# A change to a kernel

A Trainium2 kernel in raw Bass. Each change is traced through the code before it is run; then its result is given, and at the end why.

## The inputs

From the reference program:

~~~python
kernel_name = 'mk_vit_tower_d2_tok_img1024_r4_6803d2'
~~~

The reference program's inputs, by name, type and shape:

~~~text
x: float32 [16, 3, 96, 96]
L0_tok_W: float32 [768, 256]
L0_attn_fwd_Wz: float32 [4, 256, 256]
L0_attn_fwd_bz: float32 [4, 256]
L0_attn_fwd_Wh: float32 [4, 256, 256]
L0_attn_fwd_bh: float32 [4, 256]
L0_attn_bwd_Wz: float32 [4, 256, 256]
L0_attn_bwd_bz: float32 [4, 256]
L0_attn_bwd_Wh: float32 [4, 256, 256]
L0_attn_bwd_bh: float32 [4, 256]
L0_attn_fusion_W: float32 [256, 512]
L0_attn_fusion_b: float32 [256]
L0_attn_ln_gamma: float32 [256]
L0_attn_ln_beta: float32 [256]
L0_ffn_gate_w: float32 [8, 256]
L0_ffn_gate_up_proj: float32 [8, 2048, 256]
L0_ffn_down_proj: float32 [8, 256, 1024]
L1_attn_wq: float32 [8, 256, 64]
L1_attn_wk: float32 [8, 256, 64]
L1_attn_wv: float32 [8, 256, 64]
L1_attn_wo: float32 [8, 64, 256]
L1_attn_w_lr: float32 [256, 2]
L1_attn_w_target: float32 [256, 256]
L1_attn_w_gates: float32 [256, 8]
L1_attn_rms_w: float32 [256]
L1_ffn_ln1_g: float32 [256]
L1_ffn_ln1_b: float32 [256]
L1_ffn_w1: float32 [1024, 256]
L1_ffn_b1: float32 [1024]
L1_ffn_ln2_g: float32 [1024]
L1_ffn_ln2_b: float32 [1024]
L1_ffn_w2: float32 [256, 1024]
L1_ffn_b2: float32 [256]
~~~

## The kernel

This version passes the check below. Parts that the changes do not touch are left out, as marked.

~~~python
from contextlib import ExitStack
import concourse.bass as bass
from concourse import mybir
F32 = mybir.dt.float32
F32R = mybir.dt.float32r
ALU = mybir.AluOpType
ACT = mybir.ActivationFunctionType
AX_X = mybir.AxisListType.X
P = 128
B, S = 16, 36
T = B * S
H = 256
KH = H // P
NT = T // 2
TT = 96
JT = NT // TT
# ... lines 17 to 19 left out
UNITS = 4
STEPS = L * UNITS
E = 8
I = 1024
KI = I // P
HEADS, DH = 8, 64
AT = 2 * S
NAT = T // AT
EPS = 1e-5
# ... lines 29 to 31 left out
C = 192
CT = C // TT
PASSES = T // C
RUNS = (E, E * (PASSES - 1))
ROW = H + 1 + E
# ... lines 37 to 43 stand in the diff
LN_ATT = 20
# ... lines 45 to 51 stand in the diff
        def sem(name):
            return ctx.enter_context(nc.semaphore(name))
        bank = ctx.enter_context(nc.psum_tensor("bank", [P, 8, 512], F32))
        xp = sb("xp", [P, KF, T])
        wt = sb("wt", [P, KF, H])
        wg = sb("wg", [P, L, 2, 2, KH, H])
        wf = sb("wf", [P, 4, H])
        vec = sb("vec", [P, V_N])
        wr = sb("wr", [P, KH, E])
        wqkv = xp[:].rearrange("p k t -> p (k t)")[:, 0:KH * 3 * HEADS * DH].rearrange("p (k n) -> p k n", k=KH)
        wga = sb("wga", [P, KH, HEADS])
        wo = wt[:, 0:4, :]
# ... lines 64 to 66 left out
        ident = sb("ident", [P, P])
# ... lines 68 to 72 left out
        mean_i = sb("mean_i", [P, 1])
# ... lines 74 to 81 left out
        zz = [sb(f"zz{i}", [P, KH, NT]) for i in range(2)]
        aa = [sb(f"aa{i}", [P, KH, NT]) for i in range(2)]
        tt = [sb(f"tt{i}", [P, KH, NT]) for i in range(2)]
# ... lines 85 to 88 left out
        sq = [sb(f"sq{i}", [P, KH, NT]) for i in range(2)]
        stat = [sb(f"stat{i}", [TT, 6]) for i in range(2)]
# ... lines 91 to 93 left out
        rm = [sb(f"rm{i}", [TT, 6]) for i in range(2)]
        rmoe = sb("rmoe", [TT, 6])
        fbias = sb("fbias", [P, KH])
        scratch = sb("scratch", [P, max(4 * C, T)])
# ... lines 98 to 104 stand in the diff
        s_tok = sem("s_tok")
        s_h0 = sem("s_h0")
        s_mean = sem("s_mean")
        s_cen = sem("s_cen")
        s_sq = sem("s_sq")
        s_pre = sem("s_pre")
        s_st = sem("s_st")
# ... lines 112 to 118 stand in the diff
        s_zmm = sem("s_zmm"); s_hmm = sem("s_hmm")
        s_gz = sem("s_gz"); s_gt = sem("s_gt")
        s_clip = sem("s_clip"); s_edge = sem("s_edge")
# ... lines 122 to 125 left out
        s_v = sem("s_v")
        chain = [0]
        def link(dve, ins):
            chain[0] += 1
            ins.then_inc(s_v, 1)
            dve.wait_ge(s_v, chain[0])
# ... lines 132 to 138 left out
        def spread_bank(i):
            return 5 + i % 2
        def spreads(i):
            return i + 1 if i < LN_MOE else i - 1
# ... lines 143 to 154 left out
        def half(n):
            return slice(n * NT, (n + 1) * NT)
# ... lines 157 to 166 left out
        wgf = wg[:].rearrange("p l d g k n -> p (l d g k n)")
# ... lines 168 to 174 left out
        before = sb("before", [TT, TT]); not_before = sb("not_before", [TT, TT], mybir.dt.bfloat16)
        ones16 = sb("ones16", [TT, TT], mybir.dt.bfloat16)
        rone = sb("rone", [1, 1]); flag = sb("flag", [1, 1], mybir.dt.int32)
        xtok = wgf[0:TT, 0:6 * ROW].rearrange("p (j n) -> p j n", n=ROW)
        back = wgf[0:TT, 0:6 * H].rearrange("p (j n) -> p j n", n=H)
        xs = [wgf[0:TT, 1600 + i * CT * ROW:1600 + (i + 1) * CT * ROW].rearrange("p (u n) -> p u n", n=ROW) for i in range(NX)]
        yw = [wgf[0:TT, 3200 + i * CT * H:3200 + (i + 1) * CT * H].rearrange("p (u n) -> p u n", n=H) for i in range(2)]
        first = wgf[0:TT, 4232:4232 + 6 * C].rearrange("p (j c) -> p j c", c=C)
        seat_row = wgf[0:TT, 4232 + 6 * C:4232 + 7 * C]
        seat0 = sb("seat0", [TT, 6])
# ... lines 185 to 191 stand in the diff
        s_logit = sem("s_logit"); s_max = sem("s_max"); s_exp = sem("s_exp"); s_msk = sem("s_msk"); s_rank = sem("s_rank")
        s_place = sem("s_place"); s_comb = sem("s_comb"); s_xtp = sem("s_xtp"); s_xt = sem("s_xt"); s_id = sem("s_id"); s_empty = sem("s_empty")
        s_clear = sem("s_clear"); s_move = sem("s_move"); s_back = [sem(f"s_back{n}") for n in range(2)]
# ... lines 195 to 209 left out
        sc, pt = [[x[0:AT].rearrange("p k t -> p (k t)").rearrange("p (e t) -> p e t", t=AT) for x in b]
                  for b in (zz + tt[:1], aa)]
# ... lines 212 to 215 left out
        s_ptp = sem("s_ptp"); s_pt = sem("s_pt"); s_o = sem("s_o"); s_oc = sem("s_oc")
        s_wo = sem("s_wo"); s_ha = sem("s_ha")
        q1 = arena[:, 0:2048].rearrange("p (k n) -> p k n", k=KH)
        q2 = arena[:, 2048:4096].rearrange("p (k n) -> p k n", k=KI)
        w1 = wup[1][:, 0, :].rearrange("p (k n) -> p k n", k=KH)
# ... lines 221 to 240 stand in the diff
            w_rows, x_rows = [x.rearrange("(k p) n -> p k n", p=P) for x in (w_tok, patches)]
            for g, ks in enumerate(FIRST_ROWS):
                sp.dma_start(wt[:, ks, :], w_rows[:, ks, :]).then_inc(s_in[g], 16)
                sp.dma_start(xp[:, ks, half(0)], x_rows[:, ks, half(0)]).then_inc(s_in[g], 16)
            for g in range(2):
                ks = slice(3 * g, 3 * g + 3)
                sp.dma_start(xp[:, ks, half(1)], x_rows[:, ks, half(1)]).then_inc(s_in[len(FIRST_ROWS) + g], 16)
            sp.dma_start(vec[:], vecs).then_inc(s_load["vec"], 16)
            for l in range(L):
                sp.dma_start(wg[:, l], w_gru[l].rearrange("d g (k p) n -> p d g k n", p=P)).then_inc(s_load[f"wg{l}"], 16)
# ... lines 251 to 256 stand in the diff
                             empty[:, u:u + 1, :].broadcast_to([TT, E * PASSES, ROW])).then_inc(s_clear, 16)
            sp.dma_start(mixed.rearrange("(g p) n -> p g n", p=TT),
                         empty[:, 0:1, 0:H].broadcast_to([TT, (T + SPARE) // TT, H])).then_inc(s_clear, 16)
            def up_load(c, x):
                if x >= 2:
                    sp.wait_ge(ps[c]["gu"], (x - 1) * KI)
                sp.dma_start(wup[x % 2][:], w_up[x % E].rearrange("(k p) n -> p k n", p=P)).then_inc(s_upw[c][x % 2], 16)
            def down_load(c, x):
                if x >= 2:
                    sp.wait_ge(ps[c]["dmm"], x - 1)
                sp.dma_start(wdn[x % 2], w_down[x % E].rearrange("(k p) n -> p k n", p=P)).then_inc(s_dnw[c][x % 2], 16)
            def rows_load(c, x):
                if x >= NX:
                    sp.wait_ge(ps[c]["yw"], x - NX + 1)
                for u in range(CT):
                    at = x % E * T + (c + x // E) * C + u * TT
                    sp.dma_start(xs[x % NX][:, u, :], slots[at:at + TT, :]).then_inc(s_rows[c][x % NX], 16)
            up_load(0, 0)
            down_load(0, 0)
            sp.wait_ge(s_tok, 4)
            sp.dma_start(wqkv, w_qkv.rearrange("(k p) n -> p k n", p=P)).then_inc(s_load["wqkv"], 16)
            sp.dma_start(wo, w_o.rearrange("(k p) n -> p k n", p=P)).then_inc(s_load["wo"], 16)
            sp.dma_start(wga[:], w_gates.rearrange("(k p) n -> p k n", p=P)).then_inc(s_load["wga"], 16)
            up_load(0, 1)
            down_load(0, 1)
            sp.wait_ge(s_move, 16 * 12)
# ... lines 283 to 289 left out
            sp.wait_ge(s_flag, 1)
            with sp.If(sp.value_load(flag[0:1, 0:1]) > 0):
                sp.wait_ge(ps[0]["yw"], E)
# ... lines 293 to 296 left out
                for i in range(2):
                    sp.wait_ge(s_mix[1][i], 16 * CT * RUNS[1] // 2)
            for i in range(2):
                sp.wait_ge(s_mix[0][i], 16 * CT * RUNS[0] // 2)
            for n in range(2):
                sp.dma_start(back[:, n * JT:(n + 1) * JT, :],
                             mixed[n * NT:(n + 1) * NT, :].rearrange("(j p) n -> p j n", p=TT)).then_inc(s_back[n], 16)
# ... lines 304 to 310 stand in the diff
        def _(pool):
            pool.memset(zero16[:], 0.0).then_inc(s_const, 1)
            pool.memset(ident[:], 0.0).then_inc(s_const, 1)
            pool.memset(cmask[:], MASKED).then_inc(s_const, 1)
            pool.memset(half_neg[:], -0.5).then_inc(s_const, 1)
            pool.iota(ranks[:], pattern=[[-1, E], [0, 6]], base=E, channel_multiplier=0,
                      allow_small_or_imprecise_dtypes=True).then_inc(s_const, 1)
            pool.iota(first_slot[:], pattern=[[T, E], [0, 6]], base=0, channel_multiplier=0,
# ... lines 319 to 335 left out
            def power(i):
                pool.wait_ge(s_ve, i + 1)
                if 2 <= i < LN_MOE or i >= LN_MLP:
                    pool.wait_ge(s_bc, spreads(i - 2))
                n = i - LN_MOE
                root = rmoe[:, n * JT:(n + 1) * JT] if 0 <= n < 2 else rm[i % 2][:, 0:3]
                pool.tensor_tensor(root, ve[i % 2][:], half_neg[0:TT, :], ALU.pow).then_inc(s_pow, 1)
            power(LN_IN)
            def edge(s):
                at = 0 if s % 2 == 0 else S - 1
                pool.wait_ge(s_clip, s + 1)
                pool.memset(ac[:, at::S], 0.0).then_inc(s_edge, 1)
            for it in range(STEPS):
# ... lines 349 to 354 left out
                if it >= 2:
                    i = LN_GRU + it - 2
                    pool.wait_ge(s_sq, i + 1)
                    pool.tensor_tensor(sq[i % 2][:, 0, :], sq[i % 2][:, 0, :], sq[i % 2][:, 1, :], ALU.add).then_inc(s_pre, 1)
# ... lines 359 to 376 left out
            def mix(c):
                for x in range(RUNS[c]):
# ... lines 379 to 382 left out
                    for u in range(CT):
                        pool.indirect_dma_start(out=mixed, out_offset=bass.IndirectOffsetOnAxis(ap=token[i][:, u:u + 1], axis=0),
                                                in_=yw[i][:, u, :], in_offset=None, bounds_check=T + SPARE - 1,
                                                compute_op=ALU.add).then_inc(s_mix[c][i], 16)
            mix(0)
            pool.wait_ge(s_flag, 1)
            with pool.If(pool.value_load(flag[0:1, 0:1]) > 0):
                pool.wait_ge(s_mix[0][1], 16 * CT * RUNS[0] // 2)
# ... lines 391 to 402 stand in the diff
                to = sq[i % 2][:, 0, :]
                for m in range(1, KI):
                    pool.wait_ge(s_gsq, n * KI + m + 1)
                    if m > 1:
# ... lines 407 to 412 stand in the diff
            def stay_warm(count, b=7, rows=P):
                for _ in range(count):
                    pe.matmul(bank[0:rows, b, 0:NT], zero16[:, 0:rows], zero16[:], start=True, stop=True)
            def ln_mean(i, src):
                for k in range(KH):
                    last = pe.matmul(bank[:, mean_bank(i), 0:NT], avg[:], src[:, k, :], start=(k == 0), stop=(k == KH - 1))
                last.then_inc(s_mean, 1)
            def ln_square(i):
                added = LN_GRU <= i < LN_MOE - 2
                if added:
                    pe.wait_ge(s_pre, i - LN_GRU + 1)
                else:
                    pe.wait_ge(s_sq, i + 1)
                if i >= 1:
                    pe.wait_ge(s_ve, i)
                for j in range(JT):
                    for k in range(1 if added else KH):
                        last = pe.matmul(bank[0:TT, stat_bank(i), j:j + 1], sq[i % 2][:, k, j * TT:(j + 1) * TT], mean_h[:],
                                         start=(k == 0), stop=(added or k == KH - 1))
                last.then_inc(s_st, 1)
            def out_sums(i):
                pe.wait_ge(s_stc, i - LN_OUT)
                pe.wait_ge(s_gb, 1)
                for c, src in enumerate((ysum[i % 2], sq[i % 2][:, 0, :])):
                    for j in range(JT):
                        last = pe.matmul(bank[0:TT, 4, c * JT + j:c * JT + j + 1], src[:, j * TT:(j + 1) * TT], mean_i[:],
# ... lines 439 to 452 stand in the diff
                pe.wait_ge(s_load["vec"], 16)
                for k in range(4):
                    last = pe.matmul(bank[:, 4, m:m + 1], wf[:, k, m * P:(m + 1) * P], vec[:, V_BET + k % 2:V_BET + k % 2 + 1],
                                     start=(k == 0), stop=(k == 3))
                last.then_inc(s_wb, 1)
            def ln_pair(i, ready, step=1):
                for n in range(2):
                    pe.wait_ge(ready, (n + 1) * step)
                    ln_mean(i + n, h[:, :, half(n)])
# ... lines 462 to 464 left out
                pe.wait_ge(s_cen, i + 2)
# ... lines 466 to 505 left out
            def products(s, g):
# ... lines 507 to 516 left out
                for m in range(KH):
                    for k in range(KH):
                        src = xn[:, k, half(n)] if l == 0 else xx[u][:, k, :]
# ... lines 520 to 730 left out
            def scores(t):
# ... lines 732 to 736 left out
                if t == 1:
                    pe.wait_ge(s_norm, spreads(LN_ATT + 1))
                for o in range(2):
                    pe.matmul(bank[0:AT, b + o, 0:4 * AT], identb[:], cmask4[:], start=True, stop=False,
                              skip_group_check=True)
# ... lines 742 to 755 left out
            def values(t):
                pe.wait_ge(s_pt, t + 1)
                pe.wait_ge(s_vgc, t + 1)
                if t >= 1:
                    pe.wait_ge(s_oc, t)
                else:
                    pe.wait_ge(s_qkc, 16)
                for e in range(HEADS):
                    r = slice(64 * (e % 2), 64 * (e % 2) + 64)
                    last = pe.matmul(bank[r, 4, (e // 2) * AT:(e // 2 + 1) * AT],
# ... lines 766 to 791 stand in the diff
            gates()
            scores(0)
# ... lines 794 to 797 left out
            for t in range(NAT):
# ... lines 799 to 801 left out
                if t + 2 < NAT:
                    scores(t + 2)
                else:
                    project(0, t + 2 - NAT)
                if t >= 1:
                    values(t - 1)
                if t + 1 < NAT:
                    tokens(t + 1)
                turn(t)
# ... lines 811 to 830 stand in the diff
                    pe.wait_ge(s_xs, n + 1)
                if q >= 2:
                    pe.wait_ge(s_gel, q - 1)
                for k in range(KH):
                    for part in (xh[n], xl[n]):
# ... lines 836 to 855 stand in the diff
                out_sums(LN_OUT + n)
# ... lines 857 to 888 stand in the diff
                sc_.wait_ge(s_cen, i + 1)
                if i >= 2:
                    sc_.wait_ge(s_st, i - 1)
                sc_.activation(sq[i % 2][:], ln_target(i), ACT.Square).then_inc(s_sq, 1)
            def affine(i, gain, shift):
                sc_.wait_ge(s_norm, spreads(i))
                for m in range(KH):
                    if LN_GRU <= i < LN_MOE:
                        src, dst = yy[(i - LN_GRU) % UNITS][:, m, :], xx[(i - LN_GRU) % UNITS][:, m, :]
                    else:
                        src = dst = xn[:, m, half(i % 2)]
                    last = sc_.activation(dst, src, ACT.Identity, scale=vec[:, gain + m:gain + m + 1],
                                          bias=vec[:, shift + m:shift + m + 1] if shift is not None else 0.0)
# ... lines 902 to 905 left out
            sc_.wait_ge(s_load["vec"], 16)
            sc_.wait_ge(s_vconst, 7)
            for it in range(STEPS + 1):
                if it < STEPS:
# ... lines 910 to 914 left out
                    for m in range(KH):
                        last = sc_.activation(aa[it % 2][:, m, :], bank[:, m, 0:NT], ACT.Sigmoid, scale=-1.0,
                                              bias=nbz[:, c + m:c + m + 1])
# ... lines 918 to 920 left out
                if it == 2:
                    sc_.wait_ge(s_load["wf"], 16)
                    for k in range(4):
                        sc_.activation(wfs[:, k, :], wf[:, k, :], ACT.Identity,
                                       scale=vec[:, V_GAM + k % 2:V_GAM + k % 2 + 1], bias=0.0).then_inc(s_wfs, 1)
                if 0 <= it - 3 < STEPS - UNITS:
                    affine(LN_GRU + it - 3, V_GAM, V_BET)
                if it < STEPS:
# ... lines 929 to 931 left out
                    for m in range(KH):
                        last = sc_.activation(tt[it % 2][:, m, :], bank[:, 2 + m, 0:NT], ACT.Tanh,
                                              bias=vec[:, V_BH + c + m:V_BH + c + m + 1])
# ... lines 935 to 942 left out
            for j in range(6):
                if j % 2 == 0:
                    sc_.wait_ge(s_xtp, j // 2 + 1)
                last = sc_.activation(xtok[:, j, 0:H], bank[0:TT, j // 2, j % 2 * H:(j % 2 + 1) * H], ACT.Identity,
                                      scale=rmoe[:, j:j + 1], bias=0.0)
# ... lines 948 to 997 left out
            def keep_heads(q):
                n, c, m = q // 8, q % 8 // 4, q % 4
                sc_.wait_ge(s_qk, q + 1)
                sc_.activation((qt, kt)[c][:, m, half(n)], bank[:, head_bank(q), 0:NT], ACT.Copy,
                               scale=DH ** -0.5 if c == 0 else 1.0).then_inc(s_qkc, 1)
            def keep_gates():
                sc_.wait_ge(s_gates, 1)
                sc_.activation(gex[:].rearrange("p t e -> p (t e)"), bank[0:AT, 4, 0:NAT * HEADS], ACT.Exp,
                               scale=-1.0).then_inc(s_ge, 1)
# ... lines 1007 to 1012 left out
            def keep_turned(t):
# ... lines 1014 to 1016 left out
                sc_.activation(pt[t % 2][:].rearrange("p (b e) t -> p b (e t)", b=2),
                               bank[0:AT, 2:4, 0:4 * AT], ACT.Copy).then_inc(s_pt, 1)
            def keep_out(t):
                sc_.wait_ge(s_o, t + 1)
                sc_.activation(ot[:, :, t * AT:(t + 1) * AT],
                               bank[:, 4, 0:4 * AT].rearrange("p (e t) -> p e t", e=4),
                               ACT.Copy).then_inc(s_oc, 1)
# ... lines 1024 to 1029 left out
            for t in range(NAT):
# ... lines 1031 to 1035 left out
                if t + 1 < NAT:
                    keep_tokens(t + 1)
                if t + 2 < NAT:
                    exponents(t + 2)
                keep_turned(t)
            keep_out(NAT - 1)
# ... lines 1042 to 1071 stand in the diff
            dve.memset(mean_h[:], 1.0 / H).then_inc(s_vconst, 1)
            dve.memset(mean_i[:], 1.0 / I).then_inc(s_vconst, 1)
            dve.memset(avg[:], 1.0 / H).then_inc(s_vconst, 1)
            dve.memset(asum[:], 0.0).then_inc(s_vconst, 1)
            def out_var(i):
                stat_, msq_, var_, ve_ = (x[i % 2] for x in (stat, msq, var, ve))
                dve.wait_ge(s_st, i + 1)
                dve.tensor_copy(stat_[:], bank[0:TT, 4, 0:6]).then_inc(s_stc, 1)
                dve.wait_ge(s_stc, i - LN_OUT + 1)
# ... lines 1081 to 1090 stand in the diff
                dve.wait_ge(s_mean, i + 1)
                dve.tensor_tensor(ln_target(i), ln_source(i), wide(mean_bank(i)), ALU.subtract).then_inc(s_cen, 1)
            def ln_eps(i):
                e2 = {LN_ATT: RMS_EPS, LN_MLP: EPS}.get(i - i % 2)
                gain, shift = (1.0, EPS) if e2 is None else (1.0 + e2, e2 * EPS)
                dve.wait_ge(s_st, i + 1)
                if i >= 2:
                    dve.wait_ge(s_pow, i - 1)
                dve.tensor_scalar(ve[i % 2][:], bank[0:TT, stat_bank(i), 0:3], gain, shift, ALU.mult, ALU.add).then_inc(s_ve, 1)
            def ln_norm(i):
                dve.wait_ge(s_bc, spreads(i))
                dve.tensor_tensor(ln_target(i), ln_target(i), wide(spread_bank(i)), ALU.mult).then_inc(s_norm, 1)
# ... lines 1103 to 1117 left out
            dve.tensor_copy(cmask4[:].rearrange("p (e t) -> p e t", e=4),
                            cmask[:].rearrange("p (o t) -> p o t", o=1).broadcast_to([AT, 4, AT])).then_inc(s_vconst, 1)
# ... lines 1120 to 1137 left out
            def recur(s):
# ... lines 1139 to 1141 left out
                to = y if s < UNITS else b
# ... lines 1143 to 1285 left out
            def ternary_scale():
                dve.wait_ge(s_absp, 1)
                dve.tensor_scalar(wsi[:], bank[:, 7, 0:2], 1.0 / (H * I), 1e-5, ALU.mult, ALU.max).then_inc(s_absp, 1)
# ... lines 1289 to 1291 left out
            def ternary(c):
                w, q = ((w1, q1), (w2, q2))[c]
                flat = w.rearrange("p k n -> p (k n)")
                dve.tensor_scalar(qtmp[:, 0, :], flat, ws[:, c:c + 1], -0.5, ALU.mult, ALU.is_lt).then_inc(s_v, 1)
                dve.tensor_scalar(qtmp[:, 1, :], flat, ws[:, c:c + 1], 0.5, ALU.mult, ALU.is_gt).then_inc(s_v, 1)
                chain[0] += 2
                dve.wait_ge(s_v, chain[0])
                link(dve, dve.tensor_tensor(q[:].rearrange("p k n -> p (k n)"), qtmp[:, 1, :], qtmp[:, 0, :], ALU.subtract))
            def split_shift():
# ... lines 1301 to 1313 stand in the diff
                    dve.wait_ge(s_ptp, t - NSC + 1)
                x, b = sc[t % NSC], (0, 5)[t % 2]
                s4 = bank[0:AT, b:b + 2, 0:4 * AT].rearrange("p b (e t) -> p b e t", e=4)
                link(dve, dve.tensor_reduce(rmax[t % 2][:].rearrange("p (b e) -> p b e", b=2), s4, AX_X, ALU.max))
                dve.tensor_tensor(x.rearrange("p (b e) t -> p b e t", b=2), s4,
                                  rmax[t % 2][:].rearrange("p (b e o) -> p b e o", b=2, o=1).broadcast_to([AT, 2, 4, AT]),
                                  ALU.subtract).then_inc(s_scf, 1)
            def softmax_out(t):
# ... lines 1322 to 1328 left out
                dve.tensor_tensor(x[:], x[:], rden[:].rearrange("p (e o) -> p e o", o=1).broadcast_to([AT, HEADS, AT]),
                                  ALU.mult).then_inc(s_pn, 1)
# ... lines 1331 to 1340 left out
            def add_attention(n):
                dve.wait_ge(s_wo, n + 1)
                dve.tensor_tensor(h[:, :, half(n)], bank[:, 2 * n:2 * n + 2, 0:NT], h[:, :, half(n)],
                                  ALU.add).then_inc(s_ha, 1)
            def split_rows(n):
                dve.wait_ge(s_aff, affine_count(LN_MLP + n))
                link(dve, dve.tensor_copy(xh[n], xn[:, :, half(n)]))
                dve.tensor_tensor(xl[n], xn[:, :, half(n)], xh[n].bitcast(F32), ALU.subtract).then_inc(s_xs, 1)
# ... lines 1349 to 1361 stand in the diff
                    return
                to, i = ysum[n], LN_OUT + n
                dve.wait_ge(s_gel, q + 1)
                if k == 1:
                    dve.wait_ge(s_st, i - 1)
# ... lines 1367 to 1400 stand in the diff
    from concourse.bass_utils import run_bass_kernel_spmd
    a = {k: np.asarray(v) for k, v in inputs.items()}
    c = np.ascontiguousarray
    px = a["x"].reshape(B, 3, 6, 16, 6, 16).transpose(0, 1, 3, 5, 2, 4).reshape(T, FLAT)
    def cols(v):
        return v.reshape(-1, P).T
    gru = np.stack([np.stack([a[f"L0_attn_{d}_W{g}"] for g in "zh"], 1) for d in ("fwd", "bwd")], 1)
    bias = [np.stack([a["L0_attn_fwd_b" + g], a["L0_attn_bwd_b" + g]], 1) for g in "zh"]
# ... lines 1409 to 1422 stand in the diff
    slots = nc.dram_tensor("slots", (E * T, ROW), F32).ap()
    mixed = nc.dram_tensor("mixed", (T + SPARE, H), F32).ap()
    args = [nc.dram_tensor(k, v.shape, mybir.dt.from_np(v.dtype), kind="ExternalInput").ap() for k, v in arrays.items()]
    out = nc.dram_tensor("tower_out", (T, H), F32, kind="ExternalOutput").ap()
    tower(nc, *args, slots, mixed, out)
    r = run_bass_kernel_spmd(nc, [arrays], core_ids=[0])
    return r.results[0]["tower_out"].reshape(B, S, H)
~~~

## The check

Each version is built for the chip and then run in the instruction-level simulator with its race detector on. The run must end, and the outputs must be finite and agree with the reference within bounds. A version can fail by a data race, a semaphore race, a deadlock, NaN or inf, wrong values, a read of memory that it has not written, or a refusal by the build. The simulator fills memory that was never written with NaN and refuses most reads of bytes that still belong to an earlier tile.

## Change 1, to the kernel above

~~~diff
--- before.py
+++ after.py
@@ -37,7 +37,7 @@
 SPARE = C
 NX = 3
 V_BZ, V_BH, V_GAM, V_BET, V_FB, V_RMS = 0, 16, 32, 34, 36, 38
-V_L1G, V_L1B, V_B1, V_GB2, V_B2, V_N = 40, 42, 44, 52, 68, 70
+V_L1G, V_L1B, V_B1, V_GB2, V_N = 40, 42, 44, 52, 68
 LN_IN = 0
 LN_GRU = 2
 LN_MOE = 18
@@ -45,7 +45,7 @@
 LN_MLP = 22
 LN_OUT = 24
 LN_ALL = 24
-def tower(nc, patches, w_tok, w_gru, w_fus, vecs, w_gate, w_up, w_down, w_qkv, w_gates, w_o, w_1, w_2, slots, mixed, out):
+def tower(nc, patches, w_tok, w_gru, w_fus, vecs, w_gate, w_up, w_down, w_qkv, w_gates, w_o, w_1, w_2, b_2, slots, mixed, out):
     with ExitStack() as ctx:
         def sb(name, shape, dt=F32):
             return ctx.enter_context(nc.sbuf_tensor(name, shape, dt))
@@ -98,7 +98,7 @@
         ac = scratch[:, 0:KH * NT]
         ysum = [scratch[:, i * NT:(i + 1) * NT] for i in range(2)]
         s_load = {n: sem("s_load_" + n) for n in
-                  ("wg0", "wg1", "wg2", "wg3", "wf", "vec", "wr", "wqkv", "wga", "wo", "w1", "w2")}
+                  ("wg0", "wg1", "wg2", "wg3", "wf", "vec", "wr", "wqkv", "wga", "wo", "w1", "w2", "b2")}
         s_in = [sem(f"s_in{k}") for k in range(KF)]
         s_const = sem("s_const")
         s_vconst = sem("s_vconst")
@@ -112,7 +112,6 @@
         s_stc = sem("s_stc")
         s_ve = sem("s_ve")
         s_pow = sem("s_pow")
-        s_rm = sem("s_rm")
         s_bc = sem("s_bc")
         s_norm = sem("s_norm")
         s_aff = sem("s_aff")
@@ -185,7 +184,7 @@
         empty = sb("empty", [TT, CT, ROW])
         token = [sb(f"token{i}", [TT, CT], mybir.dt.int32) for i in range(2)]
         arena = sb("arena", [P, 6400], F32R)
-        spare = sb("spare", [P, 2304])
+        spare = sb("spare", [P, 4 * H])
         wfs = spare[:, 0:4 * H].rearrange("p (k n) -> p k n", k=4)
         zero16 = sb("zero16", [P, NT], mybir.dt.bfloat16)
         sg, gt = [[scratch[:, (2 * c + i) * C:(2 * c + i + 1) * C] for i in range(2)] for c in range(2)]
@@ -221,20 +220,27 @@
         w2 = wup[1][:, 1, :].rearrange("p (k n) -> p k n", k=KI)
         qtmp = wup[0]
         asum = sb("asum", [P, 2]); ws = sb("ws", [P, 2]); wsi = sb("wsi", [P, 2])
-        OUTWARD = {2: (0,), 3: (1,), 5: (2,), 6: (3,), 8: (4,), 9: (5,), 10: (6,), 12: (7,)}
+        OUTWARD = {3: 0, 4: 1, 5: 2, 6: 3, 7: 4, 8: 5, 9: 6, 11: 7, 12: 8, 14: 9, 15: 10}
         xh, xl = [[arena[:, 4096 + (2 * n + c) * KH * NT:4096 + (2 * n + c + 1) * KH * NT]
                    .rearrange("p (k t) -> p k t", t=NT) for n in range(2)] for c in range(2)]
         gy = [wgf[:, n * KI * NT:(n + 1) * KI * NT].rearrange("p (k t) -> p k t", t=NT) for n in range(2)]
         gsq = [x[:].rearrange("p u k t -> p (u k) t") for x in (gru_x, gru_y)]
         vh = sb("vh", [P, KI, 2], F32R); vl = sb("vl", [P, KI, 2], F32R)
-        gb = sb("gb", [P, KH, 2]); gbn = sb("gbn", [P, KH])
-        s_gb = sem("s_gb"); s_mg = sem("s_mg")
+        parts = sb("parts", [P, 4, 2, NT], F32R)
+        def part(q, c):
+            slot = q % 4 if q < KI else (q - KI + 4) % 6
+            return parts[:, slot, c, :] if slot < 4 else (xh, xl)[c][0][:, slot - 4, :]
+        b2row = sb("b2row", [TT, H]); grow = sb("grow", [TT, H]); brow = sb("brow", [TT, H])
+        nrw = [sb(f"nrw{i}", [TT, 3]) for i in range(2)]
+        s_gb = sem("s_gb"); s_split = sem("s_split"); s_ow = sem("s_ow"); s_tile = sem("s_tile")
+        s_ht = sem("s_ht"); s_htc = sem("s_htc"); s_base = sem("s_base")
         oc = wgf[0:TT, 8 * T:8 * T + 6 * H].rearrange("p (t n) -> p t n", n=H)
+        base = wgf[0:TT, 8 * T + 6 * H:8 * T + 12 * H].rearrange("p (t n) -> p t n", n=H)
         s_acc = sem("s_acc")
         s_accy = sem("s_accy")
         s_abs = sem("s_abs"); s_absp = sem("s_absp"); s_q2 = sem("s_q2")
-        s_xs = sem("s_xs"); s_u = sem("s_u"); s_gel = sem("s_gel"); s_gsq = sem("s_gsq"); s_gam = sem("s_gam")
-        s_w2 = sem("s_w2"); s_fin = sem("s_fin"); s_gbp = sem("s_gbp"); s_tr = sem("s_tr"); s_trc = sem("s_trc"); s_out = sem("s_out")
+        s_xs = sem("s_xs"); s_u = sem("s_u"); s_gel = sem("s_gel"); s_gsq = sem("s_gsq")
+        s_fin = sem("s_fin"); s_gbp = sem("s_gbp"); s_out = sem("s_out")
         block = ctx.enter_context(nc.Block())
         @block.sync
         def _(sp):
@@ -251,6 +257,7 @@
                 if l == 0:
                     sp.dma_start(wf[:], w_fus.rearrange("(k p) n -> p k n", p=P)).then_inc(s_load["wf"], 16)
             sp.dma_start(wr[:], w_gate.rearrange("(k p) n -> p k n", p=P)).then_inc(s_load["wr"], 16)
+            sp.dma_start(b2row[:], b_2.broadcast_to([TT, H])).then_inc(s_load["b2"], 16)
             sp.wait_ge(s_empty, 3)
             for u in range(CT):
                 sp.dma_start(slots.rearrange("(g u p) n -> p u g n", u=CT, p=TT)[:, u],
@@ -304,7 +311,7 @@
             sp.dma_start(w1, w_1.rearrange("(k p) n -> p k n", p=P)).then_inc(s_load["w1"], 16)
             sp.dma_start(w2, w_2.rearrange("(k p) n -> p k n", p=P)).then_inc(s_load["w2"], 16)
             for j in range(6):
-                sp.wait_ge(s_trc, j + 1)
+                sp.wait_ge(s_fin, j + 1)
                 sp.dma_start(out[j * TT:(j + 1) * TT, :], oc[:, j, :]).then_inc(s_out, 16)
             sp.wait_ge(s_out, 16 * 6)
         @block.gpsimd
@@ -391,12 +398,14 @@
                 mix(1)
             for i in range(LN_ATT, LN_MLP):
                 power(i)
-            pool.wait_ge(s_q2, 1)
-            for k in range(KI):
-                pool.tensor_tensor(w2[:, k, :], q2[:, k, :].bitcast(F32),
-                                   vec[:, V_GB2 + 2 * k:V_GB2 + 2 * k + 1].broadcast_to([P, H]), ALU.mult).then_inc(s_gam, 1)
             for i in range(LN_MLP, LN_OUT):
                 power(i)
+            def add_shift(g):
+                pool.wait_ge(s_htc, g + 1)
+                pool.wait_ge(s_gb, 1)
+                rows = base[:, 2 * g:2 * g + 2, :]
+                pool.tensor_tensor(rows, rows, brow[:].rearrange("p (o n) -> p o n", o=1).broadcast_to([TT, 2, H]),
+                                   ALU.add).then_inc(s_base, 1)
             for n in range(2):
                 i = LN_OUT + n
                 pool.wait_ge(s_st, i - 1)
@@ -407,6 +416,8 @@
                         pool.wait_ge(s_acc, n * (KI - 1) + m - 1)
                     pool.tensor_tensor(to, gsq[n][:, 0, :] if m == 1 else to, gsq[n][:, m, :], ALU.add)\
                         .then_inc(s_acc, 1)
+                    if n == 1 and m in (1, 3, 5):
+                        add_shift(m // 2)
                 power(i)
         @block.tensor
         def _(pe):
@@ -439,14 +450,12 @@
                                          start=True, stop=True)
                 last.then_inc(s_st, 1)
             def ln_spread(i):
-                pe.wait_ge((s_pow if i < LN_OUT else s_rm), i + 1 if i < LN_OUT else i - LN_OUT + 1)
+                pe.wait_ge(s_pow, i + 1)
                 if i >= 2 and not LN_ATT <= i < LN_MLP:
-                    pe.wait_ge(s_norm, spreads(i - 1 if i > LN_OUT else i - 2))
-                for c in range(1 if i < LN_OUT else 2):
-                    b = spread_bank(i) if i < LN_OUT else 5 + c
-                    for j in range(JT):
-                        last = pe.transpose(bank[:, b, j * TT:(j + 1) * TT],
-                                            rm[i % 2][:, c * JT + j:c * JT + j + 1].broadcast_to([TT, P]), ident[0:TT, 0:TT])
+                    pe.wait_ge(s_norm, spreads(i - 2))
+                for j in range(JT):
+                    last = pe.transpose(bank[:, spread_bank(i), j * TT:(j + 1) * TT],
+                                        rm[i % 2][:, j:j + 1].broadcast_to([TT, P]), ident[0:TT, 0:TT])
                 last.then_inc(s_bc, 1)
             def shift_bias(m):
                 pe.wait_ge(s_load["wf"], 16)
@@ -766,26 +775,24 @@
                                      vt[:, t, e * DH:(e + 1) * DH], pt[t % 2][:, (e % 2) * 4 + e // 2, :],
                                      start=True, stop=True)
                 last.then_inc(s_o, 1)
-            def project(n, m):
-                if m == 0:
+            def project(n, m, ks=range(4)):
+                if m == 0 and 0 in ks:
                     pe.wait_ge(s_load["wo"], 16)
                     pe.wait_ge(s_oc, (n + 1) * NAT // 2)
                     pe.wait_ge(s_scf, NAT - 1)
-                for k in range(4):
+                for k in ks:
                     last = pe.matmul(bank[:, 2 * n + m, 0:NT], wo[:, k, m * P:(m + 1) * P],
                                      ot[:, k, half(n)], start=(k == 0), stop=(k == 3))
-                if m == KH - 1:
+                if m == KH - 1 and 3 in ks:
                     last.then_inc(s_wo, 1)
-            def shift_products(pairs, warm=True):
+            def shift_rows(at):
                 pe.wait_ge(s_q2, 1)
                 pe.wait_ge(s_ve, LN_MLP + 1)
-                for m, k in pairs:
-                    if warm:
-                        stay_warm(1, 1)
-                    for part in (vh, vl):
-                        last = pe.matmul(bank[:, 4, 2 * m:2 * m + 2], q2[:, k, m * P:(m + 1) * P],
-                                         part[:, k, :], start=(k == 0 and part is vh), stop=(k == KI - 1 and part is vl))
-                    if m == KH - 1 and k == KI - 1:
+                for c, k in at:
+                    for v in (vh, vl):
+                        last = pe.matmul(bank[0:TT, 4, c * H:(c + 1) * H], v[:, k, c:c + 1].broadcast_to([P, TT]), q2[:, k, :],
+                                         start=(k == 0 and v is vh), stop=(k == KI - 1 and v is vl))
+                    if k == KI - 1:
                         last.then_inc(s_gbp, 1)
             for q in range(8):
                 heads(q)
@@ -811,20 +818,13 @@
             pe.wait_ge(s_ha, 1)
             ln_mean(LN_MLP, h[:, :, half(0)])
             values(NAT - 1)
-            pairs = [(m, k) for m in range(KH) for k in range(KI)]
-            project(1, 0)
-            pe.wait_ge(s_oc, NAT)
+            shifts = [(c, k) for c in range(2) for k in range(KI)]
+            project(1, 0, range(2))
             ln_square(LN_MLP)
+            project(1, 0, range(2, 4))
+            ln_spread(LN_MLP)
             project(1, 1)
-            ln_spread(LN_MLP)
-            shift_products(pairs[:2])
-            pe.wait_ge(s_ha, 2)
-            ln_mean(LN_MLP + 1, h[:, :, half(1)])
-            shift_products(pairs[2:5])
-            pe.wait_ge(s_cen, LN_MLP + 2)
-            shift_products(pairs[5:7])
-            ln_square(LN_MLP + 1)
-            stay_warm(3, 1)
+            shift_rows(shifts[:5])
             def hidden(q):
                 n, m = q // KI, q % KI
                 if m == 0:
@@ -836,20 +836,31 @@
                         last = pe.matmul(bank[:, m % 2, 0:NT], q1[:, k, m * P:(m + 1) * P], part[:, k, :],
                                          start=(k == 0 and part is xh[n]), stop=(k == KH - 1 and part is xl[n]))
                 last.then_inc(s_u, 1)
-            def outward(q):
+            def outward(q, tiles=range(JT)):
                 n, k = q // KI, q % KI
-                if n == 0:
-                    pe.wait_ge(s_gam, k + 1)
-                pe.wait_ge(s_gel, q + 1)
+                pe.wait_ge(s_split, q + 1)
                 if q == 0:
+                    pe.wait_ge(s_ha, 2)
+                if q == KI:
+                    pe.wait_ge(s_htc, 3)
                     pe.wait_ge(s_norm, spreads(LN_MLP + 1))
-                if q == KI:
-                    pe.wait_ge(s_norm, spreads(LN_OUT))
-                for m in range(KH):
-                    last = pe.matmul(bank[:, 2 + m, 0:NT], w2[:, k, m * P:(m + 1) * P], gy[n][:, k, :],
-                                     start=(k == 0), stop=(k == KI - 1))
-                if k == KI - 1:
-                    last.then_inc(s_w2, 1)
+                for j in tiles:
+                    to = bank[0:TT, 2 + j // 2, j % 2 * H:(j % 2 + 1) * H] if n == 0 else bank[0:TT, 5 + j, 0:H]
+                    for c in range(2):
+                        last = pe.matmul(to, part(q, c)[:, j * TT:(j + 1) * TT], q2[:, k, :],
+                                         start=(k == 0 and c == 0), stop=(k == KI - 1 and c == 1), skip_group_check=True)
+                return last
+            def rows_out(g):
+                if g == 0:
+                    pe.wait_ge(s_norm, spreads(LN_MLP))
+                else:
+                    pe.wait_ge(s_htc, g)
+                for u in range(2):
+                    t = 2 * g + u
+                    for m in range(KH):
+                        last = pe.transpose(bank[0:TT, 5, u * H + m * P:u * H + (m + 1) * P],
+                                            h[:, m, t * TT:(t + 1) * TT], ident[:])
+                last.then_inc(s_ht, 1)
             def close(n):
                 pe.wait_ge(s_acc, (n + 1) * (KI - 1))
                 pe.wait_ge(s_accy, (n + 1) * (KI - 1))
@@ -857,32 +868,29 @@
             for q in range(2 * KI):
                 hidden(q)
                 if q == 1:
+                    pe.wait_ge(s_ha, 2)
+                    ln_mean(LN_MLP + 1, h[:, :, half(1)])
+                    shift_rows(shifts[5:10])
+                elif q == 2:
+                    shift_rows(shifts[10:])
+                elif q == 5:
                     ln_spread(LN_MLP + 1)
-                if 1 <= q <= 3:
-                    shift_products(pairs[4 + 3 * q:7 + 3 * q], False)
-                for before_it in OUTWARD.get(q, ()):
-                    outward(before_it)
-                if q == KI + 1:
+                if q in OUTWARD:
+                    outward(OUTWARD[q]).then_inc(s_ow, 1)
+                if q == 3:
+                    pe.wait_ge(s_cen, LN_MLP + 2)
+                    ln_square(LN_MLP + 1)
+                elif q in (6, 8, 10):
+                    rows_out(q // 2 - 3)
+                if q == 10:
                     close(0)
-                if q == KI + 3:
-                    ln_spread(LN_OUT)
-            for q in range(KI, 2 * KI):
-                outward(q)
-                if q == KI + 2:
-                    close(1)
-                if q == KI + 5:
-                    ln_spread(LN_OUT + 1)
-            stay_warm(4)
-            for n in range(2):
-                pe.wait_ge(s_fin, n + 1)
-                for j in range(JT):
-                    t = n * JT + j
-                    if t >= 2:
-                        pe.wait_ge(s_trc, t - 1)
-                    for m in range(KH):
-                        last = pe.transpose(bank[0:TT, t % 2, m * P:(m + 1) * P],
-                                            h[:, m, t * TT:(t + 1) * TT], ident[:])
-                    last.then_inc(s_tr, 1)
+            outward(11)
+            outward(12)
+            close(1)
+            outward(13)
+            for j in range(JT):
+                outward(14, (j,))
+                outward(15, (j,)).then_inc(s_tile, 1)
         @block.scalar
         def _(sc_):
             def squares(i):
@@ -1042,30 +1050,24 @@
             squares(LN_MLP)
             sc_.activation(awake[:], mean_h[0:1, :], ACT.Gelu)
             affine(LN_MLP, V_L1G, V_L1B)
-            squares(LN_MLP + 1)
-            def mean_part(n):
-                sc_.wait_ge(s_gb, 1)
-                sc_.wait_ge(s_bc, spreads(LN_OUT + n))
-                for m in range(KH):
-                    last = sc_.activation((zz, tt)[n][1][:, m, :], bank[:, 6, 0:NT], ACT.Identity, scale=gb[:, m, 0:1],
-                                          bias=gbn[:, m:m + 1])
-                last.then_inc(s_mg, 1)
+            def keep_rows(g):
+                sc_.wait_ge(s_ht, g + 1)
+                sc_.activation(base[:, 2 * g:2 * g + 2, :], bank[0:TT, 5, 0:2 * H].rearrange("p (t n) -> p t n", n=H),
+                               ACT.Copy).then_inc(s_htc, 1)
             for n in range(2):
                 for m in range(KI):
                     q = n * KI + m
-                    if q == KI + 5:
-                        mean_part(0)
                     sc_.wait_ge(s_u, q + 1)
                     sc_.activation(gy[n][:, m, :], bank[:, m % 2, 0:NT], ACT.Gelu, scale=wsi[:, 0:1],
                                    bias=vec[:, V_B1 + m:V_B1 + m + 1]).then_inc(s_gel, 1)
                     sc_.wait_ge(s_gel, q + 1)
                     sc_.activation(gsq[n][:, m, :], gy[n][:, m, :], ACT.Square).then_inc(s_gsq, 1)
                     if q == 1:
+                        squares(LN_MLP + 1)
+                    elif q == 5:
                         affine(LN_MLP + 1, V_L1G, V_L1B)
-            mean_part(1)
-            for t in range(6):
-                sc_.wait_ge(s_tr, t + 1)
-                sc_.activation(oc[:, t, :], bank[0:TT, t % 2, 0:H], ACT.Copy).then_inc(s_trc, 1)
+                    elif q in (7, 9, 11):
+                        keep_rows(q // 2 - 3)
         @block.vector
         def _(dve):
             dve.memset(ones[:], 1.0).then_inc(s_vconst, 1)
@@ -1081,10 +1083,6 @@
                 link(dve, dve.tensor_tensor(msq_[:], stat_[:, 0:3], stat_[:, 0:3], ALU.mult))
                 link(dve, dve.tensor_tensor(var_[:], stat_[:, 3:6], msq_[:], ALU.subtract))
                 dve.tensor_scalar(ve_[:], var_[:], 0.0, EPS, ALU.max, ALU.add).then_inc(s_ve, 1)
-            def out_root(i):
-                x = rm[i % 2]
-                dve.wait_ge(s_pow, i + 1)
-                dve.tensor_tensor(x[:, 3:6], stat[i % 2][:, 0:3], x[:, 0:3], ALU.mult).then_inc(s_rm, 1)
             def wide(b):
                 return bank[:, b:b + 1, 0:NT].broadcast_to([P, KH, NT])
             def ln_center(i):
@@ -1301,13 +1299,12 @@
                 gbv = vec[:, V_GB2:V_GB2 + 16].rearrange("p (k c) -> p k c", c=2)
                 link(dve, dve.tensor_copy(vh[:], gbv))
                 dve.tensor_tensor(vl[:], gbv, vh[:].bitcast(F32), ALU.subtract).then_inc(s_q2, 1)
-            def product_shift():
-                dve.wait_ge(s_gbp, 1)
-                link(dve, dve.tensor_scalar(gb[:], bank[:, 4, 0:4].rearrange("p (m c) -> p m c", c=2),
-                                            wsi[:, 1:2], None, ALU.mult))
-                for m in range(KH):
-                    link(dve, dve.tensor_tensor(gb[:, m, 1:2], gb[:, m, 1:2], vec[:, V_B2 + m:V_B2 + m + 1], ALU.add))
-                dve.tensor_scalar(gbn[:], gb[:, :, 1], -1.0, None, ALU.mult).then_inc(s_gb, 1)
+            def keep_shift():
+                dve.wait_ge(s_gbp, 2)
+                dve.wait_ge(s_load["b2"], 16)
+                dve.tensor_copy(grow[:], bank[0:TT, 4, 0:H])
+                dve.scalar_tensor_tensor(out=brow[:], in0=bank[0:TT, 4, H:2 * H], scalar=wsi[0:TT, 1:2], in1=b2row[:],
+                                         op0=ALU.mult, op1=ALU.add).then_inc(s_gb, 1)
             def softmax_in(t):
                 dve.wait_ge(s_sc, t + 1)
                 if t >= NSC:
@@ -1349,13 +1346,9 @@
             add_attention(0)
             ln_center(LN_MLP)
             ln_eps(LN_MLP)
+            ln_norm(LN_MLP)
+            split_rows(0)
             add_attention(1)
-            ln_norm(LN_MLP)
-            ln_center(LN_MLP + 1)
-            split_rows(0)
-            ln_eps(LN_MLP + 1)
-            ln_norm(LN_MLP + 1)
-            split_rows(1)
             def sum_hidden(q):
                 n, k = q // KI, q % KI
                 if k == 0:
@@ -1367,34 +1360,62 @@
                 else:
                     dve.wait_ge(s_accy, n * (KI - 1) + k - 1)
                 dve.tensor_tensor(to, gy[n][:, 0, :] if k == 1 else to, gy[n][:, k, :], ALU.add).then_inc(s_accy, 1)
-            def take_product(n):
-                dve.wait_ge(s_w2, n + 1)
-                dve.wait_ge(s_bc, spreads(LN_OUT + n))
-                tmp, root = zz[0] if n == 0 else tt[0], aa[n]
-                link(dve, dve.tensor_copy(root[:, 0, :], bank[:, 5, 0:NT]))
-                dve.scalar_tensor_tensor(out=tmp[:], in0=bank[:, 2:4, 0:NT], scalar=wsi[:, 1:2],
-                                         in1=root[:, 0:1, :].broadcast_to([P, KH, NT]), op0=ALU.mult,
-                                         op1=ALU.mult).then_inc(s_norm, 1)
-            def close(n):
-                tmp, tmp2 = (zz, tt)[n]
-                dve.wait_ge(s_norm, spreads(LN_OUT + n))
-                dve.wait_ge(s_mg, n + 1)
-                link(dve, dve.tensor_tensor(tmp[:], tmp[:], tmp2[:], ALU.subtract))
-                dve.tensor_tensor(h[:, :, half(n)], h[:, :, half(n)], tmp[:], ALU.add).then_inc(s_fin, 1)
+            def split_hidden(q):
+                n, k = q // KI, q % KI
+                dve.wait_ge(s_gel, q + 1)
+                if 4 <= q < KI:
+                    dve.wait_ge(s_ow, q - 3)
+                elif q >= KI + 2:
+                    dve.wait_ge(s_ow, q - 5)
+                gain = vec[:, V_GB2 + 2 * k:V_GB2 + 2 * k + 1]
+                link(dve, dve.tensor_scalar(part(q, 0), gy[n][:, k, :], gain, None, ALU.mult))
+                dve.scalar_tensor_tensor(out=part(q, 1), in0=gy[n][:, k, :], scalar=gain, in1=part(q, 0).bitcast(F32),
+                                         op0=ALU.mult, op1=ALU.subtract).then_inc(s_split, 1)
+            def take_mean(n, j):
+                t = n * JT + j
+                if n == 0:
+                    product = bank[0:TT, 2 + j // 2, j % 2 * H:(j % 2 + 1) * H]
+                    dve.wait_ge(s_ow, KI)
+                else:
+                    product = bank[0:TT, 5 + j, 0:H]
+                    dve.wait_ge(s_tile, j + 1)
+                return dve.scalar_tensor_tensor(out=oc[:, t, :], in0=grow[:], scalar=stat[n][:, j:j + 1], in1=product,
+                                                op0=ALU.mult, op1=ALU.subtract)
+            def root(n):
+                dve.wait_ge(s_pow, LN_OUT + n + 1)
+                return dve.tensor_scalar(nrw[n][:], rm[n][:, 0:3], wsi[0:TT, 1:2], -1.0, ALU.mult, ALU.mult)
+            def close(n, j):
+                t = n * JT + j
+                dve.wait_ge(s_base, t // 2 + 1)
+                dve.scalar_tensor_tensor(out=oc[:, t, :], in0=oc[:, t, :], scalar=nrw[n][:, j:j + 1], in1=base[:, t, :],
+                                         op0=ALU.mult, op1=ALU.add).then_inc(s_fin, 1)
             for q in range(2 * KI):
+                split_hidden(q)
+                if q == 0:
+                    ln_center(LN_MLP + 1)
                 sum_hidden(q)
-                if q == 4:
-                    product_shift()
-                if q == KI + 2:
+                if q == 2:
+                    keep_shift()
+                elif q == 3:
+                    ln_eps(LN_MLP + 1)
+                elif q == 4:
+                    ln_norm(LN_MLP + 1)
+                elif q == 6:
+                    split_rows(1)
+                elif q == KI + 3:
                     out_var(LN_OUT)
-                    out_root(LN_OUT)
-                if q == KI + 4:
-                    take_product(0)
-            close(0)
+            for j in range(JT):
+                last = take_mean(0, j)
             out_var(LN_OUT + 1)
-            out_root(LN_OUT + 1)
-            take_product(1)
-            close(1)
+            link(dve, last)
+            link(dve, root(0))
+            for j in range(JT):
+                close(0, j)
+            for j in range(JT):
+                last = take_mean(1, j)
+            link(dve, root(1))
+            for j in range(JT):
+                close(1, j)
 def kernel(**inputs):
     import numpy as np
     import concourse.bacc as bacc
@@ -1409,14 +1430,14 @@
     gb2 = np.stack([cols(a["L1_ffn_ln2_g"]), cols(a["L1_ffn_ln2_b"])], 2).reshape(P, 16)
     vecs = np.concatenate([cols(bias[0]), cols(bias[1]), cols(a["L0_attn_ln_gamma"]), cols(a["L0_attn_ln_beta"]),
                            cols(a["L0_attn_fusion_b"]), cols(a["L1_attn_rms_w"]), cols(a["L1_ffn_ln1_g"]),
-                           cols(a["L1_ffn_ln1_b"]), cols(a["L1_ffn_b1"]), gb2, cols(a["L1_ffn_b2"])], 1)
+                           cols(a["L1_ffn_ln1_b"]), cols(a["L1_ffn_b1"]), gb2], 1)
     qkv = np.concatenate([a[f"L1_attn_w{n}"].transpose(1, 0, 2).reshape(H, HEADS * DH) for n in "qkv"], 1)
     arrays = {
         "patches": px.T, "w_tok": a["L0_tok_W"], "w_gru": gru.transpose(0, 1, 2, 4, 3),
         "w_fus": a["L0_attn_fusion_W"].T, "vecs": vecs, "w_gate": a["L0_ffn_gate_w"].T,
         "w_up": a["L0_ffn_gate_up_proj"].transpose(0, 2, 1), "w_down": a["L0_ffn_down_proj"].transpose(0, 2, 1),
         "w_qkv": qkv, "w_gates": a["L1_attn_w_gates"][:, [0, 2, 4, 6, 1, 3, 5, 7]], "w_o": a["L1_attn_wo"].reshape(HEADS * DH, H),
-        "w_1": a["L1_ffn_w1"].T, "w_2": a["L1_ffn_w2"].T,
+        "w_1": a["L1_ffn_w1"].T, "w_2": a["L1_ffn_w2"].T, "b_2": a["L1_ffn_b2"].reshape(1, H),
     }
     arrays = {k: c(v) for k, v in arrays.items()}
     nc = bacc.Bacc("TRN2", target_bir_lowering=False, num_devices=1)
~~~

### Trace

1. Hunks in order.
- `V_B2` dropped, `V_N` 68; `b_2` argument; `s_load["b2"]`; `s_rm` removed; `spare` shrunk to 4·H.
- New `OUTWARD`, `parts` [P,4,2,288] F32R, `part()` (slots 4, 5 alias `xh[0]`/`xl[0]`), `b2row`, `grow`, `brow`, `nrw`, `base` in `wgf`; semaphores `s_split`, `s_ow`, `s_tile`, `s_ht`, `s_htc`, `s_base`.
- SP: `b2row` load; output DMAs wait on `s_fin`.
- Pool: `w2` scaling removed; `add_shift` updates `base`.
- PE: `ln_spread` simplified; `project` split by `ks`; `shift_rows` into bank 4; `outward` token-major into banks 2, 3 (n=0) and 5, 6, 7 (n=1); `rows_out` into bank 5; new order.
- ACT: `mean_part` and final copies removed; `keep_rows`; `squares(23)` and `affine(23)` moved.
- DVE: `keep_shift`, `split_hidden`, `take_mean`, `root`, `close`; new order.
- Host: `b2` leaves `vecs`, becomes `b_2`.

2. Layout. `vecs` ends with `gb2` at 52..68, matching `V_N` = 68. `gy` fills `wgf` 0..4608, `oc` 4608..6144, `base` 6144..7680. With STEPS = 16 norms between LN_GRU = 2 and LN_MOE = 18, L = 4, so `wg` holds 4·2·2·2·256 = 8192 floats and `base` fits. `xh`/`xl` end at 4096 + 4·576 = 6400, the arena's size. SBUF: +9216 (`parts`) +3072 (three rows) +24 −5120 (`spare`), about 7 KiB net; the total cannot be formed because lines 64 to 93 are partly left out. Whether left-out lines use `spare` past 1024 is likewise not printed.

3. Accumulation in `outward`, n = 0. `to = bank[0:TT, 2 + j // 2, j % 2 * H:(j % 2 + 1) * H]` gives j=0: bank 2, columns 0..256; j=1: bank 2, columns 256..512; j=2: bank 3, columns 0..256. The flag is `start=(k == 0 and c == 0)`, and the j loop sits inside each call, so all three groups are open from q=0 to q=7. Do two open groups share a bank and quadrants? Tiles j=0 and j=1 both cover partitions 0..96 of bank 2.
- q=0, j=0, c=0: start; clears bank 2's bits, writes, sets columns 0..256. c=1 adds.
- q=0, j=1, c=0: start again. The Trainium skill, "PSUM — Partial Sum Buffer", states that a first matmul clears the written-bits of the whole 2 KiB bank on the quadrants it writes, and that a second such start makes the first group's next matmul overwrite, with no error. Columns 0..256 lose their bits.
- q=1, j=0, c=0: no start, bits clear, so it overwrites the k=0 partial; c=1 adds.
- q=2..7: bits set, all add.
Tile j=0 ends with k=1..7 only. Tiles j=1 and j=2 are complete. `skip_group_check=True` is on these matmuls, so the group check is asked not to object. `take_mean(0, 0)` carries the short product into `oc[:, 0, :]`: output rows 0..95 lack one eighth of the hidden contraction, finite and wrong on every schedule.

4. Other groups. For n = 1, banks 5, 6, 7 hold one group each. `shift_rows` runs c=0 (k=0..7, stop) before c=1 starts in bank 4; the second start clears bits and leaves data, so `grow` reads a complete sum. `project(1, 0)` stays open in bank 2 across `ln_square(22)`, which writes `stat_bank(22)`; that function is left out. `ln_spread(22)` writes bank 5 + 0 = 5, after the group's stop.

5. Bank 4. `shift_rows` waits `s_ve ≥ 23`, the read of `ln_eps(22)`. `keep_out(7)` reads bank 4; `project(1, 0, ..)` waits `s_oc ≥ 2·8/2 = 8` first. `keep_shift` reads after `s_gbp ≥ 2`. Can `ln_square(23)` or `out_sums` write bank 4 during that read? At q=3 PE first runs `outward(0)` (`s_split ≥ 1`), then `ln_square(23)`, which waits `s_cen`, `s_sq`, `s_ve ≥ 23`; none of these follows `keep_shift`, traced after `sum_hidden(2)`. This matters only if `stat_bank(23)` is 4, which is not printed. `out_sums` waits `s_gb ≥ 1`, carried by the `brow` instruction behind the `grow` copy.

6. `grow` on DVE. The copy has no increment, yet `take_mean` reads it much later; the `link` in `split_hidden(3)` waits on a later DVE instruction in between. The Trainium skill, "VectorE: DVE Perf Modes", states that an intervening DVE op or a semaphore removes a stale same-engine read. Closed on that basis.

7. Slots of `part`. q=0..7: 0,1,2,3,0,1,2,3; q=8..15: 4,5,0,1,2,3,4,5. `s_ow` counts `outward(0..10)`, value x+1 after `outward(x)`. q=4 waits 1 (`outward(0)`); q=7 waits 4; q=10 overwrites the slot of q=4 and waits 5; q=14 the slot of q=8, waits 9; q=15 waits 10, reached at PE q=14. q=8 and 9 overwrite `xh[0]`/`xl[0]`, last read by `hidden(7)`; `s_gel ≥ 9` needs `s_u ≥ 9`, and the Trainium skill, "TensorE: Matmul & The Clock Gate", states matmuls start and end in program order.

8. Deadlock. PE q=5: `ln_spread(23)` needs `s_pow ≥ 24`, from `ln_eps(23)` at DVE q=3, from `ln_square(23)` at PE q=3, from `squares(23)` at ACT q=1, from `ln_center(23)` after `ln_mean(23)` at PE q=1: acyclic. DVE q=4: `split_hidden(4)` needs `outward(0)` (PE q=3); `ln_norm(23)` then blocks until PE q=5's `ln_spread`, which precedes `outward(2)`; `outward(1)` needs only `s_split ≥ 2`. ACT `affine(23)` after q=5 is met; `hidden(7)` needs `s_gel ≥ 6`; `hidden(8)` needs `split_rows(1)` at DVE q=6, whose `s_gel ≥ 7` and `s_ow ≥ 3` precede it. `close(0)` at PE q=10 needs `s_accy ≥ 7` (DVE q=7). `outward(8)` at PE q=12 needs `s_htc ≥ 3`, given after ACT q=11. Pool `add_shift(2)` follows `s_gsq ≥ 14`. `out_var(25)` needs `close(1)`, whose `s_accy ≥ 14` precedes it on DVE. The run ends.

9. Bank 5 and `base`. `rows_out(0)` waits for `ln_norm(22)`; `rows_out(g)` waits `s_htc ≥ g`; `outward(8)` waits `s_htc ≥ 3` and `ln_norm(23)` for bank 6. Banks 2, 3 are rewritten after `s_ha ≥ 2`. `close` waits `s_base ≥ t//2 + 1`: 1,1,2,2,3,3. In the n=1 tail `take_mean(1, j)` reads bank 5+j while PE writes 6+j, a different bank. `close(1, j)` reads `oc` written by `take_mean`; `link(dve, root(1))` stands between. `link(dve, last)` attaches its increment to `take_mean(0, 2)`, traced before the links of `out_var(25)`, so `s_v` values arrive one early there: the wait after `msq_` can be met by that increment, leaving `var_` reading `msq_` without a true wait. Earlier still, `stat_` is guarded by `s_stc`. This is a possible race, met at the very end of the run.

10. Operands. `take_mean` and the `brow` instruction take one PSUM input each; Pool touches only SBUF; `parts` is written as F32R before its matmul reads.

11. Weighing. The lost k=0 partial of step 3 is certain and occurs at `outward(1)`, but shows only in the output comparison. The misnumbered link of step 9 is also in the code: the count for `msq_` is N+1, which `take_mean(0, 2)` supplies, so `var_` reads `msq_` and `ve_` reads `var_` each with its wait met one instruction early. That holds on every schedule, and the race detector acts during the run, before outputs are compared. The forecast is a data race on `msq_` in `out_var(LN_OUT + 1)`, with wrong values behind it.

Verdict before the run: it fails with a data race (chance of passing: 2 in 100).

### Result

The version failed with a data race.

~~~text
RaceCondition: Single-core race (core 0)
READ(msq1) without proper synchronization with prior op WRITE(msq1) which is DVE instruction #459, but this READ is only synchronized with DVE instructions through #458.
Prior Instruction I-6713 : DVE TensorTensor wait:S[s_stc]>=2 out=[dt.float32@msq1_set:[[3, 96], [1, 3]]] in=[dt.float32@stat1_set:[[6, 96], [1, 3]], dt.float32@stat1_set:[[6, 96], [1, 3]]] op=AluOpType.mult  update:S[s_v]++1
Current Instruction I-6715 : DVE TensorTensor wait:S[s_v]>=82 out=[dt.float32@var1_set:[[3, 96], [1, 3]]] in=[dt.float32@stat1_set+3:[[6, 96], [1, 3]], dt.float32@msq1_set:[[3, 96], [1, 3]]] op=AluOpType.subtract  update:S[s_v]++1
~~~

## Trying a fix

Step 9 found it: the subtract into `var1` waits `s_v>=82`, a count filled early by `link(dve, last)` on `take_mean(0, 2)`, so the `msq1` write, #459, is uncovered. That link must precede `out_var(LN_OUT + 1)`. Step 3's second start in bank 2 needs mending too.

~~~diff
--- before.py
+++ after.py
@@ -849,5 +849,6 @@
                     for c in range(2):
                         last = pe.matmul(to, part(q, c)[:, j * TT:(j + 1) * TT], q2[:, k, :],
-                                         start=(k == 0 and c == 0), stop=(k == KI - 1 and c == 1), skip_group_check=True)
+                                         start=(k == 0 and c == 0 and (n == 1 or j != 1)),
+                                         stop=(k == KI - 1 and c == 1), skip_group_check=True)
                 return last
             def rows_out(g):
@@ -1407,6 +1408,6 @@
             for j in range(JT):
                 last = take_mean(0, j)
+            link(dve, last)
             out_var(LN_OUT + 1)
-            link(dve, last)
             link(dve, root(0))
             for j in range(JT):
~~~

Each `s_v` count now follows its instructions in program order, so the waits in `out_var(25)` cover `msq_` and `var_`. In bank 2 only tile j=0 starts; its start clears the whole bank's bits, so tile j=1 first overwrites, then adds, and tile j=0 keeps k=0. The added wait depends on DVE alone, so no cycle arises. The remaining risk is a fault in the tail after `out_var(25)`, which the race hid. Chance of passing: 86 in 100.

The patched version passed the check.

The run confirms that the two hunks together pass; neither was tested alone, and the patched version was not run on a chip. The patch cures both faults and takes nothing out of the change; DVE's wait for `take_mean(0, 2)`, moved rather than added, now stands before the `stat_` copy. The cause's "must precede" is too strong: a semaphore of its own for `take_mean` would also keep the counts true.

## Why change 1 failed

The rule comes from the code: `link` numbers its waits by call order, so `chain` is sound only if the increments of `s_v` are attached in queue order. The same `out_var` lines stand in the earlier passing kernel, where every printed `link` took its instruction at once.

A chip is exposed too: the page cited in step 6 reports stale reads on trn2 between two consecutive DVE instructions without a semaphore, and the write of `var_` directly follows that of `msq_`.

The second fault has its own rule, on the PSUM page cited in step 3: where groups in one bank and its quadrants are open together, only the first matmul issued there may start. Before the change, `outward` gave each of its two open groups a bank of its own, `2 + m`.

The trace in hindsight. Steps 9 and 11 decided it. Step 9's "a possible race" undersold it: the wait is short on every schedule, as step 11 corrected.

Steps 4 and 5 rested on the left-out `stat_bank`, and step 2 on left-out buffer sizes.

No run showed the wrong values of step 3, since the race ended the first run and the patch mended both faults at once. Step 6 closed `grow` by a chip measurement; the patch does not touch that copy, and the patched version passes in the simulator.

To carry over. Where a helper numbers waits on one counting semaphore by call order, check that each increment is attached before any later instruction on that engine is linked; a link deferred past other links meets each of their waits one instruction early.
